# A change to a kernel

A Trainium2 kernel in raw Bass. Each change is traced through the code before it is run; then its result is given, and at the end why.

## The inputs

From the reference program:

~~~python
kernel_name = 'mk_macaron_d2_jaxref_r4_6ea76e'
~~~

The reference program's inputs, by name, type and shape:

~~~text
L0_attn_x: float32 [8, 1024, 256]
L0_attn_w_qkv: float32 [256, 768]
L0_attn_w_out: float32 [256, 256]
L0_attn_b_out: float32 [256]
L0_ffn_Wr: float32 [256, 8]
L0_ffn_br: float32 [8]
L0_ffn_W_up: float32 [4, 256, 682]
L0_ffn_b_up: float32 [4, 682]
L0_ffn_W_down: float32 [8, 682, 256]
L0_ffn_b_down: float32 [8, 256]
L1_attn_ln_gamma: float32 [256]
L1_attn_ln_beta: float32 [256]
L1_attn_in_proj_w: float32 [1024, 256]
L1_attn_conv_w: float32 [512, 1, 4]
L1_attn_conv_b: float32 [512]
L1_attn_x_proj_w: float32 [96, 512]
L1_attn_dt_proj_w: float32 [512, 64]
L1_attn_dt_proj_b: float32 [512]
L1_attn_A_log: float32 [512, 16]
L1_attn_D: float32 [512]
L1_attn_out_proj_w: float32 [256, 512]
L1_ffn_W_r: float32 [256, 256]
L1_ffn_W_k: float32 [256, 256]
L1_ffn_W_v: float32 [256, 256]
L1_ffn_mu_r: float32 [256]
L1_ffn_mu_k: float32 [256]
~~~

## The kernel

This version passes the check below. Parts that the changes do not touch are left out, as marked.

~~~python
import concourse.bass as bass
from concourse import mybir
from contextlib import ExitStack
fp32 = mybir.dt.float32
bf16 = mybir.dt.bfloat16
i32 = mybir.dt.int32
ACT = mybir.ActivationFunctionType
ALU = mybir.AluOpType
AX = mybir.AxisListType
P = 128
B, L, D = 8, 1024, 256
N_TOK = B * L
LT = L // P
# ... lines 14 to 16 left out
EPS = 1e-5
# ... lines 18 to 28 left out
        self.eng, self.sem, self.base, self.n = eng, sem, 0, 0
# ... lines 30 to 48 left out
    def sb(self, name, shape, dt=fp32):
        return self.ctx.enter_context(self.nc.sbuf_tensor(f"{self.stage}_{name}", shape, dt))
    def ps(self, name, shape, dt=fp32):
        return self.ctx.enter_context(self.nc.psum_tensor(f"{self.stage}_{name}", shape, dt))
    def sem(self, name):
        self.all_sems.append(self.nc.alloc_semaphore(f"{self.stage}_{name}"))
        return self.all_sems[-1]
# ... lines 56 to 93 left out
def moe_router(nc, tag, x_in, x_out, xn_dram, Wr, br, consts, logit, fixed, front):
    with ExitStack() as ctx:
        a = Pool_(nc, ctx, tag)
        NX, NO, NN, NPS = 5, 4, 3, 8
        ident = a.sb("ident", [P, P])
        wr = a.sb("wr", [P, DH, E])
        brb = a.sb("brb", [P, E])
        neg_half = a.sb("neg_half", [P, LT])
# ... lines 102 to 105 left out
        mv = [a.sb(f"mv{u}", [P, LT, 2]) for u in range(2)]
        veps = a.sb("veps", [P, LT])
        rstd = [a.sb(f"rstd{u}", [P, LT]) for u in range(2)]
        ps = [a.ps(f"ps{k}", [P, BANK]) for k in range(NPS)]
        ident_loaded, wr_loaded, fills_ready = a.sem("ident_loaded"), a.sem("wr_loaded"), a.sem("fills_ready")
# ... lines 111 to 121 left out
        USES = [(b, "o", k) for b in range(2) for k in range(4)] if front else []
        for b_ in range(B):
# ... lines 124 to 131 left out
        with nc.Block() as block:
# ... lines 133 to 264 left out
            def _(dve):
# ... lines 266 to 271 left out
                def stat(b):
                    if front:
                        summed(b)
                        dve.wait_ge(y_ready, 4 * (b + 1))
                    else:
                        dve.wait_ge(x_loaded[b % NX], x_loads(b))
                    if b:
                        dve.wait_ge(stats_ready, b)
                    for t in range(LT):
                        dve.bn_stats(stats[:, t, :], xt[b % NX][:, t, :]).then_inc(bn_ready, 1)
# ... lines 282 to 318 left out
def moe_choose(nc, tag, xn_dram, logit, slots, ident, same16, below16, pcol, trow):
    with ExitStack() as ctx:
# ... lines 321 to 354 left out
        shifted, exped = a.sem("shifted"), a.sem("exped")
# ... lines 356 to 490 left out
def moe_ffn(nc, tag, x_out, xn_dram, Wup, bup, Wdown, bdown, consts, slots):
# ... lines 492 to 495 left out
    with ExitStack() as ctx:
        a = Pool_(nc, ctx, tag)
        ident = a.sb("ident", [P, P])
# ... lines 499 to 526 left out
        with nc.Block() as block:
# ... lines 528 to 543 left out
            def _(pool):
# ... lines 545 to 556 left out
                def add(n):
# ... lines 558 to 701 left out
def qkv(nc, tag, x_in, qs, ks, vs, Wqkv, consts, group0):
    with ExitStack() as ctx:
        a = Pool_(nc, ctx, tag)
        ident = a.sb("ident", [P, P])
        w = a.sb("w", [P, DH, 3 * D])
        neg_half = a.sb("neg_half", [P, LT])
# ... lines 708 to 712 left out
        mv = [a.sb(f"mv{u}", [P, LT, 2]) for u in range(2)]
        veps = a.sb("veps", [P, LT])
        rstd = [a.sb(f"rstd{u}", [P, LT]) for u in range(2)]
        NPT = 6
        part = [[a.sb(f"part{u}_{k}", [P, BANK], bf16) for k in range(PARTS)] for u in range(NPT)]
        rest = [a.sb(f"rest{u}", [P, BANK]) for u in range(NPT)]
# ... lines 719 to 722 left out
        consts_loaded, fills_ready = a.sem("consts_loaded"), a.sem("fills_ready")
# ... lines 724 to 730 left out
        with nc.Block() as block:
# ... lines 732 to 757 left out
            def _(act):
                def turned(b, k):
                    h, q = k // 2, k % 2
                    if b >= 2 and k == 0:
                        act.wait_ge(v_ready, 4 * (b - 1))
                    act.wait_ge(psT_ready, 4 * b + k + 1)
                    act.copy(xT[b % 2][:, h, q * BANK:(q + 1) * BANK], psT[k % 2][:, :]).then_inc(psT_used, 1)
# ... lines 765 to 801 left out
            def _(pool):
# ... lines 803 to 806 left out
                def rstds(b):
                    pool.wait_ge(stats_ready, b + 1)
                    pool.tensor_scalar(veps[:, :], mv[b % 2][:, :, 1], EPS, None, ALU.add).then_inc(veps_ready, 1)
                    pool.wait_ge(veps_ready, b + 1)
                    pool.tensor_tensor(rstd[b % 2][:, :], veps[:, :], neg_half[:, :], ALU.pow).then_inc(rstd_ready, 1)
# ... lines 812 to 822 left out
            def _(pe):
# ... lines 824 to 835 left out
                for b in range(B):
# ... lines 837 to 848 left out
                    for c in range(LT // 2):
# ... lines 850 to 855 left out
                                                w[:, h, 2 * D:3 * D], start=(h == 0), stop=(h == DH - 1))
# ... lines 857 to 863 stand in the diff
                        if b:
                            dve.wait_ge(stats_ready, b)
                    dve.bn_stats(stats[:, t, :], xt[b % NX][:, t, :]).then_inc(bn_ready, 1)
                def gathered(b):
# ... lines 868 to 870 left out
                    for t in range(LT):
                        ins = dve.bn_aggr(mv[b % 2][:, t, :], stats[:, t, :])
# ... lines 873 to 882 left out
                for b in range(2):
                    for t in range(LT):
                        stat(b, t)
                    gathered(b)
                    normed(b)
                for b in range(B):
                    for c in range(QP):
# ... lines 890 to 893 left out
                        dve.tensor_tensor(rest[n % NPT][:, :], psQ[n % 4][:, :], part[n % NPT][0][:, :],
                                          ALU.subtract).then_inc(rest1, 1)
                        if b + 2 < B:
                            stat(b + 2, c)
                    if b + 2 < B:
# ... lines 899 to 904 stand in the diff
                            ins = dve.tensor_copy(
# ... lines 906 to 1240 left out
def channel_mix(nc, tag, x_in, x_out, WrT, WkT, WvT, mu, consts):
    with ExitStack() as ctx:
        a = Pool_(nc, ctx, tag)
        ident = a.sb("ident", [P, P])
        wr, wk, wv = (a.sb(n, [P, DH, D]) for n in ("wr", "wk", "wv"))
        mus = a.sb("mus", [P, 2, DH])
        omu = a.sb("omu", [P, 2, DH])
        neg_half = a.sb("neg_half", [P, LT])
# ... lines 1249 to 1253 left out
        mv = [a.sb(f"mv{u}", [P, LT, 2]) for u in range(2)]
        veps = a.sb("veps", [P, LT])
        rstd = [a.sb(f"rstd{u}", [P, LT]) for u in range(2)]
        before = a.sb("before", [P, 2, DH, L])
# ... lines 1258 to 1264 left out
        w_loaded, mu_loaded, ident_loaded = a.sem("w_loaded"), a.sem("mu_loaded"), a.sem("ident_loaded")
        omu_ready, zeros_ready = a.sem("omu_ready"), a.sem("zeros_ready")
        x_loaded, xo_stored = a.sems("x_loaded", NX), a.sems("xo_stored")
        bn_ready, stats_ready, veps_ready, rstd_ready = (a.sem(n) for n in ("bn_ready", "stats_ready", "veps_ready", "rstd_ready"))
        xn_ready, t_ready, xT_ready = a.sem("xn_ready"), a.sem("t_ready"), a.sem("xT_ready")
        before_ready, mix_ready = a.sem("before_ready"), a.sem("mix_ready")
# ... lines 1271 to 1279 stand in the diff
            return ps[order_of[(b, kind, k)] % NPS]
        with nc.Block() as block:
# ... lines 1282 to 1295 left out
            def _(pool):
                pool.memset(neg_half[:, :], -0.5).then_inc(zeros_ready, 1)
                for u in range(2):
                    pool.memset(xT[u][:, :, 0:1], 0.0).then_inc(zeros_ready, 1)
                def rstds(b):
                    pool.wait_ge(stats_ready, b + 1)
                    pool.tensor_scalar(veps[:, :], mv[b % 2][:, :, 1], EPS, None, ALU.add).then_inc(veps_ready, 1)
                    pool.wait_ge(veps_ready, b + 1)
                    pool.tensor_tensor(rstd[b % 2][:, :], veps[:, :], neg_half[:, :], ALU.pow).then_inc(rstd_ready, 1)
# ... lines 1305 to 1307 left out
                for b in range(B):
# ... lines 1309 to 1312 left out
                    for c in range(4):
                        pool.wait_ge(y_ready, 4 * b + c + 1)
                        pool.tensor_tensor(xo[b % 2][:, c, :], y[:, c, :],
                                           xt[b % NX][:, 2 * c:2 * c + 2, :].rearrange("p t d -> p (t d)"),
                                           ALU.add).then_inc(xo_ready, 1)
            @block.scalar
            def _(act):
                act.dma_start(ident[:, :], consts["ident"]).then_inc(ident_loaded, 16)
                act.dma_start(mus[:, :, :].rearrange("p a h -> p (a h)"), mu).then_inc(mu_loaded, 16)
# ... lines 1322 to 1324 left out
                def turned(b):
                    if b >= 2:
                        act.wait_ge(mix_ready, 4 * (b - 1))
                    for k in range(2 * DH):
                        h, q = k // 2, k % 2
# ... lines 1330 to 1336 stand in the diff
                        act.wait_ge(mix_ready, 4 * (b - 1) + k + 1)
                    act.activation(before[:, m, h, :], xT[b % 2][:, h, 0:L], ACT.Copy,
                                   scale=omu[:, m, h:h + 1]).then_inc(before_ready, 1)
# ... lines 1340 to 1343 left out
                    act.activation(ka[:, c // 2, (c % 2) * BANK:(c % 2 + 1) * BANK], kr[c][:, :], ACT.Square).then_inc(ka_ready, 1)
                turned(0)
# ... lines 1346 to 1354 stand in the diff
                        if b:
                            act.wait_ge(ka_ready, 4 * (b - 1) + c + 1)
                        act.activation(kr[c][:, :], bank(b, "k", c)[:, :], ACT.Relu).then_inc(kr_ready, 1)
# ... lines 1358 to 1376 stand in the diff
                        dve.wait_ge(stats_ready, b)
                    for t in range(LT):
                        dve.bn_stats(stats[:, t, :], xt[b % NX][:, t, :]).then_inc(bn_ready, 1)
                def gathered(b):
# ... lines 1381 to 1383 left out
                    for t in range(LT):
                        ins = dve.bn_aggr(mv[b % 2][:, t, :], stats[:, t, :])
                    ins.then_inc(stats_ready, 1)
                def normed(b, t):
# ... lines 1388 to 1392 left out
                    dve.tensor_scalar(xn[b % 2][:, t, :], xt[b % NX][:, t, :], mv[b % 2][:, t, 0:1],
                                      rstd[b % 2][:, t:t + 1], ALU.subtract, ALU.mult).then_inc(xn_ready, 1)
                def mixed(b):
# ... lines 1396 to 1416 stand in the diff
                    if b + 1 < B:
                        mixed(b + 1)
                    if b + 3 < B:
                        stat(b + 3)
                        gathered(b + 3)
                    for c in range(4):
# ... lines 1423 to 1426 left out
                        dve.scalar_tensor_tensor(y[:, c, :], bank(b, "v", c)[:, :], 0.5, sg[:, c, :],
                                                 ALU.mult, ALU.mult).then_inc(y_ready, 1)
# ... lines 1429 to 1432 left out
            def _(pe):
                def released(b, kind, k):
                    pe.wait_ge({"k": kr_ready, "t": xT_ready, "r": sg_ready, "v": y_ready}[kind], 4 * b + k + 1)
                def turn(dst, b, k):
                    h, q = k // 2, k % 2
                    pe.wait_ge(xn_ready, LT * b + (LT if h else 4 * q + 4))
                    for j in range(4):
# ... lines 1440 to 1446 stand in the diff
                                        start=(h == 0), stop=(h == DH - 1))
# ... lines 1448 to 1456 left out
                for i, (b, kind, k) in enumerate(USES):
                    dst = ps[i % NPS]
                    if i >= NPS:
                        released(*USES[i - NPS])
                    if kind == "t":
                        turn(dst, b, k)
                    elif kind == "k":
                        if b == 0 and k == 0:
# ... lines 1465 to 1470 stand in the diff
                            pe.wait_ge(ka_ready, 4 * b + 4)
                        by_row(dst, ka, wv, k, v_ready)
DI, NS, TAPS, DTR = 512, 16, 4, 64
IT_ = DI // P
XR = DTR + 2 * NS
EPS2 = 1e-6
DG = 32
NB = P // DG
NQ = NS // NB
UPB = IT_ * NQ * NB
def mamba_inputs(nc, tag, x_in, x_res, dd, dud, bcd, ucd, zsd, w, consts):
    with ExitStack() as ctx:
        a = Pool_(nc, ctx, tag)
        ident = a.sb("ident", [P, P])
# ... lines 1485 to 1495 left out
        neg_half = a.sb("neg_half", [P, LT])
        xt = [a.sb(f"xt{u}", [P, LT, D]) for u in range(NX)]
        xm = [a.sb(f"xm{u}", [P, LT, D]) for u in range(2)]
# ... lines 1499 to 1505 stand in the diff
        cv = [a.sb(f"cv{u}", [P, L]) for u in range(NCV)]
# ... lines 1507 to 1512 left out
        ps = [a.ps(f"ps{k}", [P, L]) for k in range(NPS)]
# ... lines 1514 to 1520 stand in the diff
        c0_ready, c_step, cv_ready, uc_ready = (a.sem(n) for n in ("c0_ready", "c_step", "cv_ready", "uc_ready"))
# ... lines 1522 to 1527 left out
        USES = [(0, "t", 0), (0, "t", 1)]
        for b_ in range(B):
            USES += [(b_, k, j) for k, j in (("u", 0), ("u", 1), ("z", 0), ("u", 2), ("z", 1), ("u", 3), ("z", 2), ("z", 3))]
            USES += [(b_ + 1, "t", 0)] if b_ + 1 < B else []
            USES += [(b_, "xp", 0)]
            USES += [(b_ + 1, "t", 1)] if b_ + 1 < B else []
            USES += [(b_, "dt", j) for j in range(IT_)]
        order_of = {use: i for i, use in enumerate(USES)}
# ... lines 1536 to 1543 left out
        def deltas(eng, b, j):
# ... lines 1545 to 1547 left out
            eng.tensor_tensor(dl[b % 2][j][:, :], pos[j][:, :], dl[b % 2][j][:, :], ALU.add).then_inc(summed(b), 1)
# ... lines 1549 to 1551 left out
            eng.tensor_tensor(du[n % NDU][:, :], dl[b % 2][j][:, :], uc[b % 2][:, j, :], ALU.mult).then_inc(multiplied(b), 1)
        with nc.Block() as block:
            @block.sync
            def _(sp):
# ... lines 1556 to 1575 left out
                for b in range(B):
# ... lines 1577 to 1592 left out
                    for c, lo in ((0, DTR), (BANK, 0)):
                        sp.dma_start(bcd[b][:, c:c + BANK], xd[lo:lo + 2 * NS, c:c + BANK]).then_inc(xd_stored, 16)
# ... lines 1595 to 1605 left out
            @block.gpsimd
            def _(pool):
# ... lines 1608 to 1635 stand in the diff
                    if b:
                        for j in range(IT_):
# ... lines 1638 to 1641 left out
            def _(act):
                def turned(b, h):
                    if b >= 2 and h == 0:
                        act.wait_ge(z_ready, IT_ * (b - 1))
                    act.wait_ge(t_ready, DH * b + h + 1)
                    act.activation(hT[b % 2][:, h, :], ps[place(b, "t", h)][:, :], ACT.Identity,
                                   scale=gamma(h), bias=beta(h)).then_inc(hT_ready, 1)
# ... lines 1649 to 1667 left out
                def x_dbl(b):
# ... lines 1669 to 1672 left out
                    for c, r in ((0, XR), (BANK, P)):
                        act.copy(xd[0:r, c:c + BANK], ps[place(b, "xp", 0)][0:r, c:c + BANK]).then_inc(xd_ready, 1)
# ... lines 1675 to 1722 left out
            def _(dve):
                def stat(b, t):
                    if t == 0:
                        dve.wait_ge(x_loaded[b % NX], 16 * (b // NX + 1))
                        if b:
                            dve.wait_ge(stats_ready, b)
                    dve.bn_stats(stats[:, t, :], xt[b % NX][:, t, :]).then_inc(bn_ready, 1)
# ... lines 1730 to 1742 stand in the diff
                    for t in range(LT):
                        ins = dve.tensor_scalar(xm[b % 2][:, t, :], xt[b % NX][:, t, :], mv[b % 2][:, t, 0:1],
# ... lines 1745 to 1750 stand in the diff
                        ins = dve.tensor_scalar(xr[:, t, :], xt[b % NX][:, t, :], one_r[b % 2][:, t:t + 1],
                                                mr[b % 2][:, t:t + 1], ALU.mult, ALU.subtract)
                    ins.then_inc(xr_ready, 1)
                def convolved(b, j):
                    n = IT_ * b + j
                    dve.wait_ge(c0_ready, n + 1)
                    for i, k in enumerate(range(TAPS - 2, -1, -1)):
                        back = TAPS - 1 - k
                        if i:
                            if b + 2 < B:
                                stat(b + 2, 2 * j + i - 1)
                            dve.wait_ge(c_step, 2 * n + i)
                        ins = dve.scalar_tensor_tensor(cv[n % NCV][:, back:], ps[place(b, "u", j)][:, 0:L - back], tap(j, k),
                                                       cv[n % NCV][:, back:], ALU.mult, ALU.add)
# ... lines 1765 to 1771 left out
                dve.wait_ge(fills_ready, 1)
# ... lines 1773 to 1851 left out
def mamba_scan(nc, tag, dd, dud, bcd, yd, w_alog, consts):
    NC = L // P
    TWICE = 7
# ... lines 1855 to 1857 left out
    with ExitStack() as ctx:
        a = Pool_(nc, ctx, tag)
        gsum = a.sb("gsum", [P, DG])
        ident = a.sb("ident", [P, P])
        aneg = a.sb("aneg", [P, UPB])
        diag = a.sb("diag", [P, NS + TWICE, NC, P])
        bt = [a.sb(f"bt{u}", [P, NC, NS]) for u in range(2)]
        ct = a.sb("ct", [P, NQ, L])
        dlt = [a.sb(f"dlt{v}", [P, NB, L]) for v in range(2)]
        duT = [a.sb(f"duT{v}", [P, NC, P]) for v in range(2)]
# ... lines 1868 to 1872 left out
        psB = [a.ps(f"psB{k}", [P, L]) for k in range(3)]
# ... lines 1874 to 1877 left out
        turned, turn_copied = a.sem("turned"), a.sem("turn_copied")
        diag_ready, diag_begun = a.sem("diag_ready"), a.sem("diag_begun")
# ... lines 1880 to 1883 left out
        def place(n, u):
            return n + NS if u and n < TWICE else n
        def due(n, c):
            if n < TWICE:
                return T_B + 2 + (n * NC + c) * 40 // (TWICE * NC)
            if n < 2 * NB:
# ... lines 1890 to 1895 stand in the diff
        def turn_count(t, last):
# ... lines 1897 to 1910 left out
        with nc.Block() as block:
            @block.sync
            def _(sp):
                sp.dma_start(ident[:, :], consts["ident"]).then_inc(consts_loaded, 16)
                sp.dma_start(du[0:NS, :], bcd[0][0:NS, :]).then_inc(du_loaded, 16)
# ... lines 1916 to 1921 left out
                def weights(b, g):
                    for k in range(NB):
                        n = NS + NB * g + k
                        sp.dma_start(ct[DG * k:DG * (k + 1), g, :],
                                     bcd[b][n:n + 1, :].to_broadcast([DG, L])).then_inc(ct_loaded[g], 16)
# ... lines 1927 to 1929 left out
                def step(b, u, last):
                    for j in range(IT_):
# ... lines 1932 to 1934 left out
                        if rows_first:
                            hold(sp, turned, TURNS * b + 2, passed)
                            sp.dma_start(du[0:NS, :], bcd[b + 1][0:NS, :]).then_inc(du_loaded, 16)
# ... lines 1938 to 1955 left out
            def _(act):
# ... lines 1957 to 1960 left out
                act.sem_inc(ys_ready, YS0)
                act.sem_inc(ys_stored, 16)
                act.wait_ge(a_step, 2)
                def block_(n, c, u):
                    ins = act.activation(diag[:, place(n, u), c, :], ident[:, :], ACT.Copy, scale=bt[u][:, c, n:n + 1])
                    if c == NC - 1:
                        ins.then_inc(diag_ready, 1)
                def out(b, j):
# ... lines 1969 to 1971 left out
                    act.copy(ys[:, :], psY[:, :]).then_inc(ys_ready, 1)
                    hold(act, ys_ready, YS0 + s + 2, passed)
                    act.dma_start(yd[b + 1][j * P:(j + 1) * P, :], ys[:, :]).then_inc(ys_stored, 16)
                def step(b, u, last):
                    slot = {t: (i + 2) % 3 for i, (kind, t) in enumerate(order(last)) if kind == "turn"}
                    for j in range(IT_):
                        act.wait_ge(dlt_loaded[j % 2], 64 * (2 * b + j // 2 + 1))
                        for q in range(SU):
# ... lines 1980 to 1984 left out
                            if t in slot:
                                act.wait_ge(turned, TURNS * b + turn_count(t, last) + 1)
                                if t == 0:
                                    act.copy(bt[1 - u][:, :, :].rearrange("p c n -> p (c n)"),
                                             psB[slot[t]][:, 0:NC * NS]).then_inc(turn_copied, 1)
                                    act.wait_ge(turn_copied, TURNS * b + turn_count(t, last) + 1)
                                else:
                                    act.copy(duT[t % 2][:, :, :].rearrange("p c d -> p (c d)"),
                                             psB[slot[t]][:, :]).then_inc(turn_copied, 1)
# ... lines 1994 to 1997 left out
                            if not last:
                                for i, (n, c) in enumerate(BLOCKS[k]):
                                    if n >= TWICE and i == 0:
                                        act.wait_ge(dB_ready, UPB * b + SU * (IT_ - 1) + NB * (n // NB + 1))
# ... lines 2002 to 2015 stand in the diff
            @block.tensor
            def _(pe):
                pe.wait_ge(consts_loaded, 48)
                pe.sem_inc(summed, SUMMED0)
                def turn_b(s, loads):
                    hold(pe, du_loaded, 16 * loads, passed)
                    for c in range(NC):
                        ins = pe.transpose(psB[s][:, c * NS:(c + 1) * NS], du[0:NS, c * P:(c + 1) * P], ident[0:NS, 0:NS])
                    ins.then_inc(turned, 1)
                def turn_u(s, src):
                    for c in range(NC):
                        ins = pe.transpose(psB[s][:, c * P:(c + 1) * P], src[:, c * P:(c + 1) * P], ident[:, :])
                    ins.then_inc(turned, 1)
                def unit(k, s, u, j):
                    g, r = k % SU // NB, k % NB
# ... lines 2031 to 2036 left out
                def sums(b, G):
                    g = G % NQ
                    pe.wait_ge(weighed, WEIGHED0 + UPB * b + NB * (G + 1))
# ... lines 2040 to 2046 left out
                def step(b, u, last):
                    uses = order(last)
                    before = order(False)
                    for i, (kind, x) in enumerate(uses):
# ... lines 2051 to 2055 left out
                        else:
                            pe.wait_ge(turn_copied, TURNS * b - TURNS * back + turn_count(y, last and not back) + 1)
# ... lines 2058 to 2066 left out
                        if q == 0:
                            pe.wait_ge(turn_copied, TURNS * b + (turn_count(j, last) + 1 if j else 2))
                        if j == 0 and q % NB == 0:
                            pe.wait_ge(diag_ready, NS * b + NB * (q // NB + 1))
                        unit(x, s, u, j)
                        G = (x - LAG_ - NB + 1) // NB
                        if (x - LAG_ - NB + 1) % NB == 0:
                            sums(b if G >= 0 else b - 1, G % (UPB // NB))
# ... lines 2075 to 2078 left out
                for c in range(0, L, BANK):
                    for r in range(NB):
                        pe.matmul(psY[DG * r:DG * (r + 1), c:c + BANK], gsum[:, :], hc[r][:, c:c + BANK], start=True, stop=False)
                sequences(pe, step)
                sums(B - 1, UPB // NB - 1)
            @block.vector
            def _(dve):
# ... lines 2086 to 2094 stand in the diff
                        dve.wait_ge(dA_ready, UPB * b + k + 1)
                        dve.wait_ge(dB_ready, UPB * b + k + 1)
                        s = {x: (i + 2) % 3 for i, (kind, x) in enumerate(order(last)) if kind == "unit"}[k]
                        dve.tensor_tensor_scan(hs[k % 2][:, :], dA[k % 2][:, :], psB[s][:, :], 0.0, ALU.mult,
                                               ALU.add).then_inc(scanned, 1)
                sequences(dve, step)
            @block.gpsimd
            def _(pool):
                for k in range(2 * NB):
                    pool.memset(hc[k][:, :], 0.0).then_inc(weighed, 1)
                pool.wait_ge(weighed, 2 * NB)
                pool.sem_inc(weighed, WEIGHED0 - 2 * NB)
                def step(b, u, last):
                    for k in range(UPB):
# ... lines 2109 to 2111 left out
                        if r == 0:
                            pool.wait_ge(summed, SUMMED0 + BEFORE + UPB // NB * b + k // NB - 1)
                        pool.wait_ge(scanned, SCANNED0 + UPB * b + k + 1)
                        pool.tensor_tensor(hc[NB * (g % 2) + r][:, :], hs[k % 2][:, :], ct[:, g, :], ALU.mult).then_inc(weighed, 1)
                sequences(pool, step)
def mamba_mix(nc, tag, x_res, yd, ucd, zsd, w_outT, d_vec, x_out, WrT, WkT, WvT, mu, consts):
    with ExitStack() as ctx:
        a = Pool_(nc, ctx, tag)
        ident = a.sb("ident", [P, P])
# ... lines 2121 to 2123 left out
        mus = a.sb("mus", [P, 2, DH])
        omu = a.sb("omu", [P, 2, DH])
        neg_half = a.sb("neg_half", [P, LT])
# ... lines 2127 to 2134 left out
        mv = a.sb("mv", [P, LT, 2])
        veps = a.sb("veps", [P, LT])
        rstd = a.sb("rstd", [P, LT])
        before = a.sb("before", [P, 2, DH, L])
# ... lines 2139 to 2145 left out
        w_loaded, mu_loaded, ident_loaded, mix_w_loaded = (a.sem(n) for n in ("w_loaded", "mu_loaded", "ident_loaded", "mix_w_loaded"))
        dv_loaded, omu_ready, fills_ready = a.sem("dv_loaded"), a.sem("omu_ready"), a.sem("fills_ready")
# ... lines 2148 to 2153 left out
        before_ready, mix_ready = a.sem("before_ready"), a.sem("mix_ready")
# ... lines 2155 to 2157 left out
        USES = [(0, kind, k) for kind in "ot" for k in range(4)]
        for b_ in range(B):
# ... lines 2160 to 2168 left out
        with nc.Block() as block:
# ... lines 2170 to 2199 left out
            def _(pool):
                pool.memset(neg_half[:, :], -0.5).then_inc(fills_ready, 1)
                pool.memset(xT[:, :, 0:1], 0.0).then_inc(fills_ready, 1)
                pool.memset(xo[0][:, 0, :], 0.0).then_inc(fills_ready, 1)
                pool.wait_ge(fills_ready, 3)
                def gates(b):
                    for j in range(IT_):
                        pool.wait_ge(zs_loaded[j], 16 * (b + 1))
                        pool.wait_ge(skip_ready, IT_ * b + j + 1)
                        pool.tensor_tensor(g[b % 2][:, j, :], g[b % 2][:, j, :], zs[j][:, :], ALU.mult).then_inc(gated, 1)
                def rstds(b):
                    pool.wait_ge(stats_ready, b + 1)
                    pool.tensor_scalar(veps[:, :], mv[:, :, 1], EPS, None, ALU.add).then_inc(veps_ready, 1)
# ... lines 2213 to 2215 left out
                    pool.tensor_tensor(rstd[:, :], veps[:, :], neg_half[:, :], ALU.pow).then_inc(rstd_ready, 1)
# ... lines 2217 to 2219 left out
                for b in range(B):
# ... lines 2221 to 2226 left out
                    for c in range(4):
                        pool.wait_ge(y_ready, 4 * b + c + 1)
                        pool.tensor_tensor(xo[b % 2][:, c, :], y[:, c, :],
                                           xt[b % NX][:, 2 * c:2 * c + 2, :].rearrange("p t d -> p (t d)"),
                                           ALU.add).then_inc(xo_ready, 1)
            @block.scalar
            def _(act):
                act.dma_start(dv[:, :], d_vec).then_inc(dv_loaded, 16)
                act.dma_start(w[:, :, :], w_outT.rearrange("(h p) e -> p h e", p=P)).then_inc(w_loaded, 16)
                act.dma_start(ident[:, :], consts["ident"]).then_inc(ident_loaded, 16)
                act.dma_start(mus[:, :, :].rearrange("p a h -> p (a h)"), mu).then_inc(mu_loaded, 16)
# ... lines 2238 to 2244 stand in the diff
                    for k in range(2 * DH):
                        h, q = k // 2, k % 2
                        act.wait_ge(t_ready, 4 * b + k + 1)
                        act.copy(xT[:, h, 1 + q * BANK:1 + (q + 1) * BANK], bank(b, "t", k)[:, :]).then_inc(xT_ready, 1)
# ... lines 2249 to 2255 stand in the diff
                    act.wait_ge(kr_ready, 4 * b + c + 1)
                    if b and c == 0:
# ... lines 2258 to 2263 stand in the diff
                        act.wait_ge(k_ready, 4 * b + c + 1)
                        if b:
# ... lines 2266 to 2275 left out
                    if b + 1 < B:
                        turned(b + 1)
# ... lines 2278 to 2285 stand in the diff
                        dve.wait_ge(g_loaded[b % 2][j], 16 * (b // 2 + 1))
                        dve.wait_ge(uc_loaded[j], 16 * (b + 1))
                        dve.scalar_tensor_tensor(g[b % 2][:, j, :], uc[j][:, :], dv[:, j:j + 1], g[b % 2][:, j, :],
                                                 ALU.mult, ALU.add).then_inc(skip_ready, 1)
                def summed(b, k):
# ... lines 2291 to 2296 left out
                    dve.tensor_tensor(x, x, bank(b, "o", k)[:, :], ALU.add).then_inc(sum_ready, 1)
# ... lines 2298 to 2300 left out
                def gathered(b):
# ... lines 2302 to 2305 left out
                    for t in range(LT):
                        ins = dve.bn_aggr(mv[:, t, :], stats[:, t, :])
                    ins.then_inc(stats_ready, 1)
                def normed(b):
# ... lines 2310 to 2312 left out
                        dve.wait_ge(t_ready, 4 * b)
                    for t in range(LT):
# ... lines 2315 to 2327 stand in the diff
                normed(0)
                for k in range(4):
                    mixed(0, k)
# ... lines 2331 to 2334 left out
                for b in range(B):
# ... lines 2336 to 2341 left out
                    for c in range(4):
# ... lines 2343 to 2346 left out
                        dve.scalar_tensor_tensor(y[:, c, :], bank(b, "v", c)[:, :], 0.5, sg[:, c, :],
                                                 ALU.mult, ALU.mult).then_inc(y_ready, 1)
# ... lines 2349 to 2355 left out
            def _(pe):
# ... lines 2357 to 2366 left out
                def turn(dst, b, k):
                    h, q = k // 2, k % 2
                    pe.wait_ge(xn_ready, LT * b + (LT if h else 4 * q + 4))
                    for j in range(4):
# ... lines 2371 to 2377 stand in the diff
                                        start=(h == 0), stop=(h == DH - 1))
                    ins.then_inc(k_ready, 1)
# ... lines 2380 to 2387 left out
                pe.wait_ge(fills_ready, 3)
# ... lines 2389 to 2399 left out
                for i, (b, kind, k) in enumerate(USES):
# ... lines 2401 to 2403 left out
                    if i >= NPS:
                        released(*USES[i - NPS])
                    if kind == "o":
                        outputs(dst, b, k)
                    elif kind == "t":
# ... lines 2409 to 2411 left out
                    elif kind == "k":
                        if b == 0 and k == 0:
# ... lines 2414 to 2419 stand in the diff
                            pe.wait_ge(ka_ready, 4 * b + 4)
                        by_row(dst, ka, wv, k, v_ready)
def constants():
# ... lines 2423 to 2427 left out
    return {
        "ident": np.eye(P, dtype=np.float32),
# ... lines 2430 to 2504 left out
        return nc.dram_tensor(name, a.shape, mybir.dt.from_np(a.dtype), kind="ExternalInput").ap()
# ... lines 2506 to 2511 left out
~~~

## The check

Each version is built for the chip and then run in the instruction-level simulator with its race detector on. The run must end, and the outputs must be finite and agree with the reference within bounds. A version can fail by a data race, a semaphore race, a deadlock, NaN or inf, wrong values, a read of memory that it has not written, or a refusal by the build. The simulator fills memory that was never written with NaN and refuses most reads of bytes that still belong to an earlier tile.

## Change 1, to the kernel above

~~~diff
--- before.py
+++ after.py
@@ -857,7 +857,6 @@
                         ins.then_inc(v_ready, 1)
             @block.vector
             def _(dve):
-                dve.wait_ge(fills_ready, 3)
                 def stat(b, t):
                     if t == 0:
                         dve.wait_ge(x_loaded[b % NX], 16 * (b // NX + 1))
@@ -899,6 +898,8 @@
                         gathered(b + 2)
                     if b >= 2:
                         dve.wait_ge(v_stored[b % 2], 64 * (b // 2))
+                    if b == 0:
+                        dve.wait_ge(fills_ready, 3)
                     for c in range(LT // 2):
                         dve.wait_ge(v_ready, 4 * b + c + 1)
                         for g in range(HG):
@@ -1271,9 +1272,9 @@
         k_ready, kr_ready, ka_ready = a.sem("k_ready"), a.sem("kr_ready"), a.sem("ka_ready")
         r_ready, sg_ready, v_ready, y_ready = a.sem("r_ready"), a.sem("sg_ready"), a.sem("v_ready"), a.sem("y_ready")
         xo_ready = a.sem("xo_ready")
-        USES = [(b, "t", k) for b in range(2) for k in range(4)]
+        USES = [(0, "t", k) for k in range(4)]
         for b_ in range(B):
-            for kind, b in (("k", b_), ("t", b_ + 2), ("r", b_), ("v", b_)):
+            for kind, b in (("k", b_), ("t", b_ + 2), ("r", b_), ("v", b_)) if b_ else (("k", 0), ("t", 1), ("r", 0), ("t", 2), ("v", 0)):
                 USES += [(b, kind, k) for k in range(4) if b < B]
         order_of = {use: i for i, use in enumerate(USES)}
         def bank(b, kind, k):
@@ -1330,7 +1331,7 @@
                         act.wait_ge(t_ready, 4 * b + k + 1)
                         act.copy(xT[b % 2][:, h, 1 + q * BANK:1 + (q + 1) * BANK], bank(b, "t", k)[:, :]).then_inc(xT_ready, 1)
                 def shifted(b, k):
-                    m, h = k // 2, k % 2
+                    m, h = 1 - k // 2, k % 2
                     if k == 0:
                         act.wait_ge(xT_ready, 4 * (b + 1))
                     if b:
@@ -1346,9 +1347,6 @@
                 act.wait_ge(omu_ready, 1)
                 for k in range(4):
                     shifted(0, k)
-                turned(1)
-                for k in range(4):
-                    shifted(1, k)
                 for b in range(B):
                     for c in range(4):
                         act.wait_ge(k_ready, 4 * b + c + 1)
@@ -1358,19 +1356,25 @@
                         if c:
                             squared(b, c - 1)
                     squared(b, 3)
-                    if b + 2 < B:
+                    if b == 0:
+                        turned(1)
+                        for k in range(4):
+                            shifted(1, k)
+                    elif b + 2 < B:
                         turned(b + 2)
                     for c in range(4):
                         act.wait_ge(r_ready, 4 * b + c + 1)
                         if b:
                             act.wait_ge(y_ready, 4 * (b - 1) + c + 1)
                         act.activation(sg[:, c, :], bank(b, "r", c)[:, :], ACT.Sigmoid).then_inc(sg_ready, 1)
-                        if b + 2 < B:
+                        if b and b + 2 < B:
                             shifted(b + 2, c)
+                    if b == 0:
+                        turned(2)
+                        for k in range(4):
+                            shifted(2, k)
             @block.vector
             def _(dve):
-                dve.wait_ge(mu_loaded, 16)
-                dve.tensor_scalar(omu[:, :, :], mus[:, :, :], -1.0, 1.0, ALU.mult, ALU.add).then_inc(omu_ready, 1)
                 def stat(b):
                     dve.wait_ge(x_loaded[b % NX], 16 * (b // NX + 1))
                     if b:
@@ -1396,21 +1400,23 @@
                     if b >= 2:
                         dve.wait_ge(r_ready, 4 * (b - 1))
                     for k in range(4):
-                        m, h = k // 2, k % 2
+                        m, h = 1 - k // 2, k % 2
                         dve.wait_ge(before_ready, 4 * b + k + 1)
                         dve.scalar_tensor_tensor(mix[b % 2][:, m, h, :], xT[b % 2][:, h, 1:1 + L], mus[:, m, h:h + 1],
                                                  before[:, m, h, :], ALU.mult, ALU.add).then_inc(mix_ready, 1)
                 stat(0)
                 gathered(0)
-                stat(1)
+                dve.wait_ge(mu_loaded, 16)
+                dve.tensor_scalar(omu[:, :, :], mus[:, :, :], -1.0, 1.0, ALU.mult, ALU.add).then_inc(omu_ready, 1)
                 for t in range(LT):
                     normed(0, t)
+                stat(1)
                 gathered(1)
+                mixed(0)
                 for t in range(LT):
                     normed(1, t)
                 stat(2)
                 gathered(2)
-                mixed(0)
                 for t in range(LT):
                     normed(2, t)
                 for b in range(B):
@@ -1440,7 +1446,7 @@
                         ins = pe.transpose(dst[:, j * P:(j + 1) * P], xn[b % 2][:, 4 * q + j, h * P:(h + 1) * P], ident[:, :])
                     ins.then_inc(t_ready, 1)
                 def keys(dst, b, c):
-                    pe.wait_ge(mix_ready, 4 * b + 4)
+                    pe.wait_ge(mix_ready, 4 * b + 2)
                     for h in range(DH):
                         ins = pe.matmul(dst[:, :], wk[:, h, (c // 2) * P:(c // 2 + 1) * P],
                                         mix[b % 2][:, 1, h, (c % 2) * BANK:(c % 2 + 1) * BANK],
@@ -1465,6 +1471,8 @@
                             pe.wait_ge(w_loaded, 48)
                         keys(dst, b, k)
                     elif kind == "r":
+                        if k == 0:
+                            pe.wait_ge(mix_ready, 4 * b + 4)
                         by_row(dst, mix[b % 2][:, 0], wr, k, r_ready)
                     else:
                         if k == 0:
@@ -1499,7 +1507,7 @@
         xr = a.sb("xr", [P, LT, D])
         stats = a.sb("stats", [P, LT, 6])
         mv = [a.sb(f"mv{u}", [P, LT, 2]) for u in range(2)]
-        veps, vr, vrr, veps2, r2 = (a.sb(n, [P, LT]) for n in ("veps", "vr", "vrr", "veps2", "r2"))
+        veps, veps2 = a.sb("veps", [P, LT]), a.sb("veps2", [P, LT])
         r1 = a.sb("r1", [P, LT])
         r12, one_r, mr = ([a.sb(f"{n}{u}", [P, LT]) for u in range(2)] for n in ("r12", "one_r", "mr"))
         hT = [a.sb(f"hT{u}", [P, DH, L]) for u in range(2)]
@@ -1514,7 +1522,7 @@
         consts_loaded, fills_ready = a.sem("consts_loaded"), a.sem("fills_ready")
         x_loaded, xr_stored = a.sems("x_loaded", NX), a.sem("xr_stored")
         bn_ready, stats_ready, p_step, scales_ready = (a.sem(n) for n in ("bn_ready", "stats_ready", "p_step", "scales_ready"))
-        r2_ready = a.sem("r2_ready")
+        r12_ready, r1_ready = a.sem("r12_ready"), a.sem("r1_ready")
         xm_ready, xr_ready = a.sem("xm_ready"), a.sem("xr_ready")
         t_ready, hT_ready = a.sem("t_ready"), a.sem("hT_ready")
         u_ready, z_ready, xp_ready, dt_ready = (a.sem(n) for n in ("u_ready", "z_ready", "xp_ready", "dt_ready"))
@@ -1608,28 +1616,23 @@
                 pool.memset(neg_half[:, :], -0.5).then_inc(fills_ready, 1)
                 pool.wait_ge(fills_ready, 1)
                 def scales(b):
-                    m, v, n = mv[b % 2][:, :, 0], mv[b % 2][:, :, 1], 5 * b
+                    m, v = mv[b % 2][:, :, 0], mv[b % 2][:, :, 1]
                     pool.wait_ge(stats_ready, b + 1)
                     if b >= 2:
                         pool.wait_ge(xm_ready, b - 1)
                         pool.wait_ge(xr_ready, b - 1)
                     if b:
-                        pool.wait_ge(scales_ready, 3 * b)
+                        pool.wait_ge(r12_ready, b)
+                        pool.wait_ge(scales_ready, 2 * b)
+                    pool.tensor_scalar(veps2[:, :], v, 1.0 + EPS2, EPS * EPS2, ALU.mult, ALU.add).then_inc(p_step, 1)
+                    pool.wait_ge(p_step, 2 * b + 1)
+                    pool.tensor_tensor(r12[b % 2][:, :], veps2[:, :], neg_half[:, :], ALU.pow).then_inc(r12_ready, 1)
                     pool.tensor_scalar(veps[:, :], v, EPS, None, ALU.add).then_inc(p_step, 1)
-                    pool.wait_ge(p_step, n + 1)
-                    pool.tensor_tensor(r1[:, :], veps[:, :], neg_half[:, :], ALU.pow).then_inc(p_step, 1)
-                    pool.wait_ge(p_step, n + 2)
-                    pool.tensor_tensor(vr[:, :], v, r1[:, :], ALU.mult).then_inc(p_step, 1)
+                    pool.wait_ge(p_step, 2 * b + 2)
+                    pool.tensor_tensor(r1[:, :], veps[:, :], neg_half[:, :], ALU.pow).then_inc(r1_ready, 1)
+                    pool.wait_ge(r1_ready, b + 1)
                     pool.tensor_scalar(one_r[b % 2][:, :], r1[:, :], 1.0, None, ALU.add).then_inc(scales_ready, 1)
-                    pool.wait_ge(p_step, n + 3)
-                    pool.tensor_tensor(vrr[:, :], vr[:, :], r1[:, :], ALU.mult).then_inc(p_step, 1)
                     pool.tensor_tensor(mr[b % 2][:, :], m, r1[:, :], ALU.mult).then_inc(scales_ready, 1)
-                    pool.wait_ge(p_step, n + 4)
-                    pool.tensor_scalar(veps2[:, :], vrr[:, :], EPS2, None, ALU.add).then_inc(p_step, 1)
-                    pool.wait_ge(p_step, n + 5)
-                    pool.tensor_tensor(r2[:, :], veps2[:, :], neg_half[:, :], ALU.pow).then_inc(r2_ready, 1)
-                    pool.wait_ge(r2_ready, b + 1)
-                    pool.tensor_tensor(r12[b % 2][:, :], r1[:, :], r2[:, :], ALU.mult).then_inc(scales_ready, 1)
                 scales(0)
                 scales(1)
                 for b in range(B):
@@ -1730,13 +1733,13 @@
                 def gathered(b):
                     dve.wait_ge(bn_ready, LT * (b + 1))
                     if b >= 2:
-                        dve.wait_ge(scales_ready, 3 * (b - 1))
+                        dve.wait_ge(scales_ready, 2 * (b - 1))
                         dve.wait_ge(xm_ready, b - 1)
                     for t in range(LT):
                         ins = dve.bn_aggr(mv[b % 2][:, t, :], stats[:, t, :])
                     ins.then_inc(stats_ready, 1)
                 def normed(b):
-                    dve.wait_ge(scales_ready, 3 * (b + 1))
+                    dve.wait_ge(r12_ready, b + 1)
                     dve.wait_ge(stats_ready, b + 1)
                     if b >= 2:
                         dve.wait_ge(t_ready, DH * (b - 1))
@@ -1745,6 +1748,7 @@
                                                 r12[b % 2][:, t:t + 1], ALU.subtract, ALU.mult)
                     ins.then_inc(xm_ready, 1)
                 def residual(b):
+                    dve.wait_ge(scales_ready, 2 * (b + 1))
                     if b:
                         dve.wait_ge(xr_stored, 16 * b)
                     for t in range(LT):
@@ -1890,6 +1894,7 @@
                 return 56 + c // 4
             return 60 + ((n - 2 * NB) * NC + c) // 5
         BLOCKS = [[(n, c) for n in range(NS) for c in range(NC) if due(n, c) == k] for k in range(2 * UPB)]
+        BY_ACT = 2
         MADE_FIRST = [(n, c) for n in range(NS) for c in range(NC) if due(n, c) < UPB]
         TURN_AT = {T_B: 0, **{SU * j + T_U: j + 1 for j in range(IT_)}}
         TURNS = len(TURN_AT)
@@ -2002,14 +2007,15 @@
                                     block_(n, c, 1 - u)
                 act.wait_ge(turned, 1)
                 act.copy(bt[0][:, :, :].rearrange("p c n -> p (c n)"), psB[0][:, 0:NC * NS]).then_inc(turn_copied, 1)
+                act.wait_ge(turned, 2)
+                act.copy(duT[0][:, :, :].rearrange("p c d -> p (c d)"), psB[1][:, :]).then_inc(turn_copied, 1)
                 act.wait_ge(turn_copied, 1)
                 for n, c in MADE_FIRST:
-                    if n < NB:
+                    if n < BY_ACT:
                         block_(n, c, 0)
-                act.wait_ge(turned, 2)
-                act.copy(duT[0][:, :, :].rearrange("p c d -> p (c d)"), psB[1][:, :]).then_inc(turn_copied, 1)
-                act.wait_ge(diag_begun, sum(n >= NB for n, c in MADE_FIRST))
-                act.sem_inc(diag_ready, sum(n >= NB and c == NC - 1 for n, c in MADE_FIRST))
+                act.wait_ge(diag_ready, BY_ACT)
+                act.wait_ge(diag_begun, NB - BY_ACT)
+                act.sem_inc(diag_ready, sum(n >= BY_ACT and c == NC - 1 for n, c in MADE_FIRST))
                 sequences(act, step)
                 out(B - 1, IT_ - 1)
                 act.wait_ge(ys_stored, 16 * (IT_ * B + 2))
@@ -2086,9 +2092,12 @@
                 dve.sem_inc(scanned, SCANNED0)
                 dve.wait_ge(turn_copied, 1)
                 dve.wait_ge(consts_loaded, 48)
-                for n, c in MADE_FIRST:
-                    if n >= NB:
-                        dve.tensor_scalar(diag[:, n, c, :], ident[:, :], bt[0][:, c, n:n + 1], None, ALU.mult).then_inc(diag_begun, 1)
+                rest = [(n, [c for m, c in MADE_FIRST if m == n]) for n in range(BY_ACT, NS)]
+                rest = [(n, len(cs)) for n, cs in rest if cs]
+                for n, m in rest:
+                    dve.tensor_tensor(diag[:, n, 0:m, :], ident[:, :].rearrange("p (o d) -> p o d", o=1).to_broadcast([P, m, P]),
+                                      bt[0][:, 0:m, n:n + 1].to_broadcast([P, m, P]), ALU.mult).then_inc(diag_begun, 1)
+                dve.wait_ge(diag_begun, len(rest))
                 def step(b, u, last):
                     for k in range(UPB):
                         dve.wait_ge(weighed, WEIGHED0 + UPB * b + k - 1)
@@ -2238,7 +2247,6 @@
                 for d_, s_ in ((wk, WkT), (wr, WrT), (wv, WvT)):
                     act.dma_start(d_[:, :, :], s_.rearrange("(h p) d -> p h d", p=P)).then_inc(mix_w_loaded, 16)
                 act.wait_ge(fills_ready, 3)
-                act.wait_ge(omu_ready, 1)
                 def turned(b):
                     if b:
                         act.wait_ge(mix_ready, 4 * b)
@@ -2249,7 +2257,7 @@
                 def shifted(b):
                     act.wait_ge(xT_ready, 4 * (b + 1))
                     for k in range(4):
-                        m, h = k // 2, k % 2
+                        m, h = 1 - k // 2, k % 2
                         act.activation(before[:, m, h, :], xT[:, h, 0:L], ACT.Copy,
                                        scale=omu[:, m, h:h + 1]).then_inc(before_ready, 1)
                 def squared(b, c):
@@ -2258,6 +2266,7 @@
                         act.wait_ge(v_ready, 4 * b)
                     act.activation(ka[:, c // 2, (c % 2) * BANK:(c % 2 + 1) * BANK], kr[c][:, :], ACT.Square).then_inc(ka_ready, 1)
                 turned(0)
+                act.wait_ge(omu_ready, 1)
                 shifted(0)
                 for b in range(B):
                     for c in range(4):
@@ -2278,8 +2287,6 @@
                         shifted(b + 1)
             @block.vector
             def _(dve):
-                dve.wait_ge(mu_loaded, 16)
-                dve.tensor_scalar(omu[:, :, :], mus[:, :, :], -1.0, 1.0, ALU.mult, ALU.add).then_inc(omu_ready, 1)
                 dve.wait_ge(dv_loaded, 16)
                 def skips(b):
                     for j in range(IT_):
@@ -2315,13 +2322,15 @@
                         dve.tensor_scalar(xn[:, t, :], xt[b % NX][:, t, :], mv[:, t, 0:1],
                                           rstd[:, t:t + 1], ALU.subtract, ALU.mult).then_inc(xn_ready, 1)
                 def mixed(b, k):
-                    m, h = k // 2, k % 2
+                    m, h = 1 - k // 2, k % 2
                     if b and k == 0:
                         dve.wait_ge(r_ready, 4 * b)
                     dve.wait_ge(before_ready, 4 * b + k + 1)
                     dve.scalar_tensor_tensor(mix[:, m, h, :], xT[:, h, 1:1 + L], mus[:, m, h:h + 1],
                                              before[:, m, h, :], ALU.mult, ALU.add).then_inc(mix_ready, 1)
                 skips(0)
+                dve.wait_ge(mu_loaded, 16)
+                dve.tensor_scalar(omu[:, :, :], mus[:, :, :], -1.0, 1.0, ALU.mult, ALU.add).then_inc(omu_ready, 1)
                 for k in range(4):
                     summed(0, k)
                 gathered(0)
@@ -2371,7 +2380,7 @@
                         ins = pe.transpose(dst[:, j * P:(j + 1) * P], xn[:, 4 * q + j, h * P:(h + 1) * P], ident[:, :])
                     ins.then_inc(t_ready, 1)
                 def keys(dst, b, c):
-                    pe.wait_ge(mix_ready, 4 * b + 4)
+                    pe.wait_ge(mix_ready, 4 * b + 2)
                     for h in range(DH):
                         ins = pe.matmul(dst[:, :], wk[:, h, (c // 2) * P:(c // 2 + 1) * P],
                                         mix[:, 1, h, (c % 2) * BANK:(c % 2 + 1) * BANK],
@@ -2414,6 +2423,8 @@
                             pe.wait_ge(mix_w_loaded, 48)
                         keys(dst, b, k)
                     elif kind == "r":
+                        if k == 0:
+                            pe.wait_ge(mix_ready, 4 * b + 4)
                         by_row(dst, mix[:, 0], wr, k, r_ready)
                     else:
                         if k == 0:
~~~

### Trace

1. Hunks in order.
- qkv: DVE's `fills_ready, 3` wait moves from the top to just before the v copies of b == 0.
- channel_mix: `USES` reordered (t0, k0, t1, r0, t2, v0, k1, t3, ...); `m = 1 - k // 2` in `shifted` and `mixed`; ACT's `turned(1)`, `turned(2)` and their `shifted` move; `omu` is computed later; the DVE prologue is reordered; `keys` waits `mix_ready` 4b+2, "r" waits 4b+4.
- mamba_inputs: `vr`, `vrr`, `r2` go; new semaphores `r12_ready`, `r1_ready`; `scales` rewritten; waits of `gathered`, `normed`, `residual` recounted.
- mamba_scan: `BY_ACT = 2`; ACT copies `duT[0]` earlier; DVE builds `diag` rows 2 and up with broadcast `tensor_tensor`; `diag_begun` now counts rows.
- mamba_mix: same `m` swap, `omu` move and `mix_ready` waits.

2. qkv. Does DVE touch a filled tile before the moved wait? The printed DVE lines before it use `stats`, `mv`, `xt`, `rest`, `psQ`, `part`; `neg_half` is read on Pool. The fills themselves are left out. The wait still precedes the first v `tensor_copy`.

3. channel_mix banks. Groups of four uses: t0, k0, t1, r0, t2, v0, k1, t3, r1, v1. This stage's `NPS` is left out; `released(*USES[i - NPS])` follows the list, so each reused bank waits for its reader's count. Counts stay monotone per kind: t0, t1, t2, t3 give `t_ready` and `xT_ready` in batch order, and ACT runs turned(0), k0 relu, turned(1), r0 sigmoid, turned(2), k1 relu, turned(3), the same order as PE.

4. Deadlock? DVE order: normed(0), stat(1), gathered(1), mixed(0), normed(1), stat(2), gathered(2), normed(2), mixed(1). mixed(0) needs `before_ready` 1 to 4 from shifted(0), which needs `omu_ready`, given before normed(0). k0 needs `mix_ready` 2. t1 needs normed(1), which follows mixed(0). r0 needs `mix_ready` 4. turned(2) waits `mix_ready` 4; shifted(2, k) waits 4+k+1 from mixed(1), which needs shifted(1), already issued, and normed(2) finished. normed(2) overwrites `xn[0]`, last read by t0; its waits are left out. No printed cycle.

5. The `m` swap. k = 0, 1 give m = 1, h = 0, 1; `keys` reads `mix[b % 2][:, 1, h]`, so 4b+2 covers both halves. `by_row(..., mix[b % 2][:, 0], ...)` needs k = 2, 3, covered by the new 4b+4 wait. `shifted` and `mixed` map k alike, so `before_ready` 4b+k+1 and the reuse wait `4 * (b - 1) + k + 1` name the same slice. In `mixed(b)`, `r_ready` 4(b-1) covers r of b-2, issued on PE after its k matmuls; the Trainium skill, "TensorE: Matmul & The Clock Gate", states that matmuls complete in program order.

6. mamba_inputs value. Old: r1·r2 = (v+EPS)^-½ · (v/(v+EPS)+EPS2)^-½ = (v(1+EPS2) + EPS·EPS2)^-½. That is the new `veps2` power. 1+1e-6 rounds in fp32 by under 1e-7, a negligible error.

7. mamba_inputs counts. `p_step` two per b (waits 2b+1, 2b+2, each issued before the next increment). `scales_ready` two per b. Reuse: `veps2` by `r12_ready, b`; `veps` and `r1` by `scales_ready, 2 * b`, which follows `r1_ready`; `r12[b % 2]` by `xm_ready`; `one_r`, `mr` by `xr_ready`. `gathered(b)` overwrites `mv[b % 2]`: 2(b-1) covers `mr` of b-2, issued after waits on `p_step` for both reads of v. `residual` lost its cover through `normed` and gains `scales_ready, 2 * (b + 1)`. Every pair has its wait.

8. mamba_scan sizes. NB = 4, NS = 16, NQ = 4, UPB = 64, NC = 8, TWICE = 7. `due` for 7 ≤ n < 8 is 56 or 57, all below 64. For n ≥ 8: 60 + ((n-8)·8+c)//5 < 64 needs (n-8)·8+c < 20: rows 8, 9 whole, row 10 with c = 0 to 3. For n < 7 the largest is T_B+2+39; `T_B` is left out, and the old prologue's need of rows 0 to 3 whole implies they are in `MADE_FIRST`. So `rest` is n = 2 to 10, nine instructions, the last with m = 4; the chunks are prefixes, so `0:m` fits.

9. Operands. `ident` as [P, 1, P] broadcast to [P, m, P], `bt[0][:, 0:m, n:n + 1]` broadcast along the last axis; both SBUF, both start at partition 0, fp32. diag[p, n, c, d] = ident[p, d]·bt[p, c, n], as before. `bt[0]` is covered by `dve.wait_ge(turn_copied, 1)`. Is value 1 ambiguous now that ACT's second copy follows with no wait on the first? The Trainium skill, "PSUM — Partial Sum Buffer", states the ScalarE queue is strict FIFO and that engine-attached increments fire on completion; the `bt` copy is the first increment.

10. `diag_ready`. Old: ACT gave 4 by blocks, waited for all DVE blocks, then added the whole rows n ≥ 4: 4 to 9, six, total 10. New: 2 by blocks, `act.wait_ge(diag_ready, BY_ACT)`, then `act.wait_ge(diag_begun, NB - BY_ACT)`, which is 2, then a `sem_inc` of 8 for rows 2 to 9. Total 10 again, but ACT has waited only for rows 2 and 3.

11. Are rows 4 to 10 ordered before PE reads them? PE waits `diag_ready, NS * b + NB * (q // NB + 1)` at j == 0: 4 at q = 0, 8 at q = 4, both met at once by the jump from 2 to 10. That wait says nothing about rows 4 to 7. The other path is the new `dve.wait_ge(diag_begun, len(rest))`: DVE scans nothing until all nine writes are complete. PE rotates three `psB` slots (`(i + 2) % 3`), and before reusing one waits either `turn_copied` (the printed `else`) or, in the branch left out, the slot's other reader, the DVE scan that increments `scanned`. Units 0 to 3 use g = 0, rows 0 to 3. With three slots, a unit at q = 4 reuses a slot of an earlier unit, whose scan follows the nine writes. `TURN_AT` puts at most the turns at `T_B` and `T_U` in between; their positions are left out, but five units across three slots force at least one reuse of a unit's slot by q = 4. The same chain orders the later rows.

12. ACT's later `diag` writes. For n < TWICE, `place(n, 1)` is n+16, away from DVE's rows. For n ≥ TWICE the blocks of `BLOCKS[k]` wait `dB_ready`, from PE units well past q = 4, so they follow DVE. Row 10, c = 4 to 7, is disjoint from `0:4`. The `sem_inc` is a sequencer instruction; the new wait for value 2 orders it after both block increments, so PE's wait for 4 has one provider.

13. The `duT[0]` copy. It reads `psB[1]` after `turned` 2; PE's `turn_copied` wait for 2 at j = 0, q = 0 still needs both copies, and its blocks are covered by step 12.

14. mamba_mix. `omu` follows skips(0) and precedes normed(0); ACT's wait sits before `shifted(0)`, its first printed reader; turned(0) does not read it. `mus` is read by `mixed` after `mu_loaded`. Counts match step 5; `r_ready, 4 * b` guards the single `mix`.

15. Weighing. No printed line yields a certain fault. The riskiest access is PE's read of `diag` rows 4 to 10, no longer covered by `diag_ready`; it is closed by `dve.wait_ge(diag_begun, len(rest))` through the scan and the `psB` slot release, whose wait is partly left out. Lesser risks are the broadcast operands at build and the moved `fills_ready` wait. The forecast is a pass, a data race on `diag` being the likeliest alternative.

Verdict before the run: it passes the check (chance of passing: 72 in 100).

### Result

The version passed the check. It also gave the right result on a Trainium2 chip.

## Why change 1 passed

A near version read memory that it had not written, or went out of bounds:

~~~text
RuntimeError: Attempt to read data for sbuf tensor s2_diag (id: 325) accessed memory that's potentially conflicting with
  - s1_w_in (line 50, 
~~~

From that version to this one:

~~~diff
--- before.py
+++ after.py
@@ -2014,4 +2014,5 @@
                     if n < BY_ACT:
                         block_(n, c, 0)
+                act.wait_ge(diag_ready, BY_ACT)
                 act.wait_ge(diag_begun, NB - BY_ACT)
                 act.sem_inc(diag_ready, sum(n >= BY_ACT and c == NC - 1 for n, c in MADE_FIRST))
~~~

The weakest place is the `mamba_scan` prologue. There ACT releases PE with one `act.sem_inc(diag_ready, ...)` while rows 0 and 1 of `diag` come from its own `block_(n, c, 0)`.

The rule comes from the Trainium skill, "PSUM — Partial Sum Buffer": a sequencer instruction waits only until earlier instructions are dispatched, not completed. An increment attached to the engine instruction, or to a drain, signals completion; a `sem_inc` does so only behind a wait or an explicit drain that covers the work.

The `sem_inc` adds 8 (rows 2 to 9, if `T_B` keeps rows 0 to 6 in `MADE_FIRST`). Without `act.wait_ge(diag_ready, BY_ACT)`, those 8 alone meet PE's `NS * b + NB * (q // NB + 1)`, which is 4 at b = 0, q = 0. This can happen once `diag_begun` reaches 2, while ACT's 16 blocks are unfinished. PE then reads `s2_diag` bytes that still belong to `s1_w_in`, as the message says. The message names no engine and no row; rows 0 and 1 are the rows that the added wait orders. The added wait holds the `sem_inc` until both block increments have arrived.

A `sem_inc` of 6 stood there before the change, behind a `diag_begun` wait on every DVE block. ACT's own rows were covered by the `duT[0]` copy, which followed the blocks in ACT's FIFO queue and gave the `turn_copied` value 2 that PE waits for at j = 0, q = 0. The change moved that copy ahead of the blocks and so removed the cover.

Rows 4 to 10 are not covered by `diag_begun, NB - BY_ACT`. They rest on `dve.wait_ge(diag_begun, len(rest))` and the `psB` slot release.

The trace in hindsight. Step 12 decided it: "the new wait for value 2 orders it after both block increments". The last step ranked PE's read of rows 4 to 10 as riskiest and did not name that wait, although the near version failed without it.

Steps 2, 3, 4, 8 and 11 rested on left-out lines: the fills, `NPS`, the waits of `normed`, `T_B`, and the slot-release branch. The run with the race detector settles, for the simulator, rows 4 to 10 and the moved `fills_ready` wait. The build accepted the broadcast operands, and the chip gave the right result.

To carry over. When work is split between engines and a bare `sem_inc` tops up a semaphore that engine instructions also increment, check whether the `sem_inc` amount alone can meet the consumer's threshold. If it can, and the consumer relies on those engine instructions, a wait that covers them or an explicit drain must stand before it, unless another wait of the consumer already covers them.
